# A change to a kernel

A Trainium2 kernel in Tile for eight cores. Each change is traced through the code before it is run; then its result is given, and at the end why.

## The inputs

From the reference program:

~~~python
kernel_name = 'mk_prb_d2_jaxref_r8_2739e7'
~~~

The reference program's inputs, by name, type and shape, before any split over the cores:

~~~text
L0_attn_hidden_states: bfloat16 [4, 512, 256]
L0_attn_w_qkv: bfloat16 [768, 256]
L0_attn_b_qkv: bfloat16 [768]
L0_attn_w_out: bfloat16 [256, 256]
L0_attn_b_out: bfloat16 [256]
L0_ffn_gate_weight: bfloat16 [16, 256]
L0_ffn_w_gate: bfloat16 [16, 256, 176]
L0_ffn_w_up: bfloat16 [16, 256, 176]
L0_ffn_w_down: bfloat16 [16, 176, 256]
L0_ffn_ws_gate: bfloat16 [256, 352]
L0_ffn_ws_up: bfloat16 [256, 352]
L0_ffn_ws_down: bfloat16 [352, 256]
L1_attn_w_qkv: bfloat16 [384, 256]
L1_attn_b_qkv: bfloat16 [384]
L1_attn_w_out: bfloat16 [256, 256]
L1_attn_b_out: bfloat16 [256]
L1_ffn_W1: bfloat16 [7, 256, 256]
L1_ffn_Wg: bfloat16 [7, 256, 256]
L1_ffn_W2: bfloat16 [7, 256, 256]
L1_ffn_Ws1: bfloat16 [256, 256]
L1_ffn_Wsg: bfloat16 [256, 256]
L1_ffn_Ws2: bfloat16 [256, 256]
L1_ffn_gate_w: bfloat16 [256, 7]
L1_ffn_gate_b: bfloat16 [7]
L1_ffn_biases: bfloat16 [7]
~~~

## The kernel

This version passes the check below.

~~~python
from contextlib import ExitStack
import concourse.bass as bass
from concourse import mybir
from concourse.libnrt import (
    PhysicalAddress,
    get_dma_mask_from_physical,
    logical_to_physical_core_id,
)
F32 = mybir.dt.float32
BF16 = mybir.dt.bfloat16
U8 = mybir.dt.uint8
I32 = mybir.dt.int32
F16 = mybir.dt.float16
ALU = mybir.AluOpType
ACTF = mybir.ActivationFunctionType
AX = mybir.AxisListType
ET = mybir.EngineType
GROUPS = [list(range(8))]
EPS = 1e-5
OFF = 72.0
DEN_MAX = 1.0e34
def input_shard_spec():
    return {"L0_attn_hidden_states": (("core_a", "core_b"), None, None)}
def _route(arm, rank):
    phys = logical_to_physical_core_id(arm.logical - arm.logical % 8 + rank)
    pa = PhysicalAddress.from_phys(phys)
    return pa, get_dma_mask_from_physical(arm.pa.phys, phys)
def kernel(tc, ins, outs):
    with ExitStack() as es:
        _build(tc, ins, outs, es)
def _build(tc, ins, outs, es):
    nc = tc.nc
    cst = es.enter_context(tc.sbuf_pool(name="cst", bufs=1))
    wk = es.enter_context(tc.sbuf_pool(name="wk", bufs=2))
    ps = es.enter_context(tc.psum_pool(name="ps", bufs=1))
    es.enter_context(tc.manual_schedule(engines={ET.PE, ET.DVE, ET.Activation}))
    def st(shape, dt, name):
        return cst.tile(shape, dt, name=name, tag=name)
    def psum_t(shape, dt=F32):
        return ps.tile(shape, dt, name="pt", tag="t", bufs=1)
    def psum_m(shape, dt=F32):
        return ps.tile(shape, dt, name="pm", tag="m", bufs=1)
    def psum_b(shape, dt=F32):
        return ps.tile(shape, dt, name="pb", tag="accb", bufs=1)
    def psum_s(shape, dt=F32):
        return ps.tile(shape, dt, name="pss", tag="s", bufs=2)
    mm = nc.tensor.matmul
    peer = st([128, 2, 2, 128], F16, "peer")
    gat = st([128, 7, 2, 256], BF16, "gat")
    cc = es.enter_context(tc.collective(replica_groups=GROUPS, shared_outs=[peer[:], gat[:]], sems=3))
    recv0, recv1, rv = cc.sems
    dr = es.enter_context(tc.tile_pool(name="dr", bufs=1, space=bass.MemoryType.DRAM))
    V, S, G, T = nc.vector, nc.scalar, nc.gpsimd, nc.tensor
    half = nc.sync.partition_id() % 2
    x_in = ins["L0_attn_hidden_states"]
    xa = st([128, 4, 256], BF16, "xa")
    for i, off in ((0, half * 256), (1, 256 - half * 256)):
        nc.sync.dma_start(
            out=xa[:, 2 * i : 2 * i + 2, :],
            in_=x_in[0, bass.ds(off, 256), :].rearrange("(t p) h -> p t h", p=128),
        )
    wq0 = st([128, 6, 256], BF16, "wq0")
    S.dma_start(out=wq0[:], in_=ins["L0_attn_w_qkv"].rearrange("(c p) h -> p c h", p=128))
    b0row = st([128, 128], BF16, "b0row")
    V.memset(b0row[:], 0.0)
    S.dma_start(out=b0row[0:6, :], in_=ins["L0_attn_b_qkv"].rearrange("(c p) -> c p", p=128))
    wsg = st([128, 2, 352], BF16, "wsg")
    wsu = st([128, 2, 352], BF16, "wsu")
    wsd = st([128, 3, 256], BF16, "wsd")
    nc.sync.dma_start(out=wsg[:], in_=ins["L0_ffn_ws_gate"].rearrange("(k p) f -> p k f", p=128))
    nc.sync.dma_start(out=wsu[:], in_=ins["L0_ffn_ws_up"].rearrange("(k p) f -> p k f", p=128))
    gw0 = st([16, 256], BF16, "gw0")
    nc.sync.dma_start(out=gw0[:], in_=ins["L0_ffn_gate_weight"][:, :])
    wo0 = st([128, 2, 256], BF16, "wo0")
    nc.sync.dma_start(out=wo0[:], in_=ins["L0_attn_w_out"].rearrange("(c p) h -> p c h", p=128))
    bo0 = st([128, 256], BF16, "bo0")
    nc.sync.dma_start(out=bo0[:], in_=ins["L0_attn_b_out"][:].partition_broadcast(128))
    wg = st([128, 2, 16, 176], BF16, "wg")
    wu = st([128, 2, 16, 176], BF16, "wu")
    wd = st([128, 22, 256], BF16, "wd")
    wd_v = ins["L0_ffn_w_down"].rearrange("e f h -> (e f) h").rearrange("(c p) h -> p c h", p=128)
    eb = (0, 3, 8, 12, 16)
    cb = (0, 4, 11, 16, 22)
    for i in range(4):
        e0, e1 = eb[i : i + 2]
        for dst, name in ((wg, "L0_ffn_w_gate"), (wu, "L0_ffn_w_up")):
            for k in range(2):
                nc.sync.dma_start(
                    out=dst[:, k, e0:e1, :],
                    in_=ins[name][e0:e1, 128 * k : 128 * k + 128, :].rearrange("e p f -> p e f"),
                )
        if i == 0:
            nc.sync.dma_start(
                out=wsd[:, 0:2, :], in_=ins["L0_ffn_ws_down"][0:256, :].rearrange("(c p) h -> p c h", p=128)
            )
            nc.sync.dma_start(out=wsd[0:96, 2, :], in_=ins["L0_ffn_ws_down"][256:352, :])
        c0, c1 = cb[i : i + 2]
        nc.sync.dma_start(out=wd[:, c0:c1, :], in_=wd_v[:, c0:c1, :])
        if i == 1:
            w1q = st([128, 3, 256], BF16, "w1q")
            nc.sync.dma_start(out=w1q[:], in_=ins["L1_attn_w_qkv"].rearrange("(c p) h -> p c h", p=128))
    w1o = st([128, 2, 256], BF16, "w1o")
    nc.sync.dma_start(out=w1o[:], in_=ins["L1_attn_w_out"].rearrange("(c p) h -> p c h", p=128))
    gw1 = st([128, 2, 7], BF16, "gw1")
    nc.sync.dma_start(out=gw1[:], in_=ins["L1_ffn_gate_w"].rearrange("(k p) e -> p k e", p=128))
    brow = st([128, 4, 32], BF16, "brow")
    bo1 = st([128, 256], BF16, "bo1")
    bv1 = st([128, 64], BF16, "bv1")
    gb1 = st([128, 7], BF16, "gb1")
    bs1 = st([128, 7], BF16, "bs1")
    V.memset(brow[:], 0.0)
    b1 = ins["L1_attn_b_qkv"][:]
    for a in range(2):
        nc.sync.dma_start(
            out=brow[4 * a : 4 * a + 4, :, 0:8],
            in_=b1[128 * a : 128 * a + 128].rearrange("(r j d) -> j r d", r=4, j=4),
        )
    nc.sync.dma_start(out=brow[8:10, :, 0:8], in_=b1[256:320].rearrange("(a r d) -> a r d", a=2, r=4))
    nc.sync.dma_start(out=gb1[:], in_=ins["L1_ffn_gate_b"][:].partition_broadcast(128))
    nc.sync.dma_start(out=bs1[:], in_=ins["L1_ffn_biases"][:].partition_broadcast(128))
    nc.sync.dma_start(out=bv1[:], in_=b1[320:384].partition_broadcast(128))
    W1 = st([128, 8, 2, 256], BF16, "W1")
    Wg = st([128, 8, 2, 256], BF16, "Wg")
    W2 = st([128, 8, 2, 256], BF16, "W2")
    for dst, name in ((W1, "L1_ffn_Ws1"), (Wg, "L1_ffn_Wsg"), (W2, "L1_ffn_Ws2")):
        nc.sync.dma_start(out=dst[:, 7, :, :], in_=ins[name].rearrange("(k p) f -> p k f", p=128))
    for dst, name in ((W1, "L1_ffn_W1"), (Wg, "L1_ffn_Wg"), (W2, "L1_ffn_W2")):
        nc.sync.dma_start(out=dst[:, 0:7, :, :], in_=ins[name].rearrange("e (k p) f -> p e k f", p=128))
    nc.sync.dma_start(out=bo1[:], in_=ins["L1_attn_b_out"][:].partition_broadcast(128))
    id32 = st([128, 128], F32, "id32")
    id16 = st([128, 128], F16, "id16")
    idb = st([128, 128], BF16, "idb")
    idm = st([128, 128], BF16, "idm")
    def ident(t, v):
        G.memset(t[:], 0.0)
        G.affine_select(
            out=t[:], in_=t[:], compare_op=ALU.not_equal, fill=v, base=0, pattern=[[-1, 128]], channel_multiplier=1
        )
    ident(id16, 1.0)
    ident(idb, 1.0)
    ident(id32, 1.0)
    nhalf = st([128, 2], F32, "nhalf")
    V.memset(nhalf[:], -0.5)
    ve = [st([128, 2], F32, f"ve{i}") for i in range(2)]
    col8 = st([128, 1], F32, "col8")
    Wz = st([128, 2, 128], F16, "Wz")
    V.memset(Wz[:], 0.0)
    Wz1 = st([128, 2, 128], BF16, "Wz1")
    V.memset(Wz1[:], 0.0)
    ones8 = st([128, 128], BF16, "ones8")
    V.memset(ones8[:], 0.0)
    V.memset(ones8[:].rearrange("p (r e) -> p r e", r=4)[:, :, 0:8], 1.0)
    bd = st([128, 4, 32], BF16, "bd")
    def bn(src, t, stt, i):
        V.bn_stats(stt[:, i, :], src[:, t, :])
    def rstd(i, c=slice(0, 2)):
        V.tensor_scalar(ve[i][:, c], mv[i][:, c, 1], EPS, None, ALU.add)
        G.tensor_tensor(rs[i][:, c], ve[i][:, c], nhalf[:, c], ALU.pow)
    def norm_to(dst, src, mv, rs, t, i):
        V.tensor_scalar(dst[:, t, :], src[:, t, :], mv[:, i, 0:1], rs[:, i : i + 1], ALU.subtract, ALU.mult)
    xn = st([128, 4, 256], F16, "xn")
    xn32 = st([128, 2, 256], F32, "xn32")
    xnT = st([128, 2, 512], F16, "xnT")
    xnT32 = st([128, 2, 256], F32, "xnT32")
    A = st([128, 2, 256], F16, "A")
    woT = st([128, 2, 256], BF16, "woT")
    M0 = st([128, 2, 256], F16, "M0")
    kb = st([128, 2], F32, "kb")
    rb0 = st([128, 256], F32, "rb0")
    b0c = st([128, 6], BF16, "b0c")
    gT0 = st([128, 2, 16], F32, "gT0")
    tmpT = st([128, 2, 256], F16, "tmpT")
    xr = st([128, 2, 256], F32, "xr")
    stt = [st([128, 2, 6], F32, f"stt{i}") for i in range(2)]
    mv = [st([128, 2, 2], F32, f"mv{i}") for i in range(2)]
    rs = [st([128, 2], F32, f"rs{i}") for i in range(2)]
    nmr = st([128, 2], F32, "nmr")
    pa = psum_m([128, 2, 256])
    for h1 in range(2):
        for o in range(2):
            mm(pa[:, h1, :], wq0[:, o, 128 * h1 : 128 * h1 + 128], wq0[:, 2 + o, :], start=o == 0, stop=o == 1)
    pb0 = psum_b([128, 6])
    mm(pb0[:], b0row[:], idb[:, 0:6], start=True, stop=True)
    bn(xa, 0, stt[0], 0)
    bn(xa, 1, stt[0], 1)
    V.bn_aggr(mv[0][:, 0, :], stt[0][:, 0, :])
    V.bn_aggr(mv[0][:, 1, :], stt[0][:, 1, :])
    rstd(0)
    V.tensor_reduce(col8[:], id32[:, 8::32], AX.X, ALU.add)
    bn(xa, 2, stt[1], 0)
    S.copy(A[:], pa[:])
    norm_to(xn, xa, mv[0], rs[0], 0, 0)
    norm_to(xn, xa, mv[0], rs[0], 1, 1)
    V.scalar_tensor_tensor(nmr[:], mv[0][:, :, 0], -1.0, rs[0][:], ALU.mult, ALU.mult)
    V.tensor_copy(b0c[:], pb0[:])
    for t in range(2):
        S.activation(xn32[:, t, :], xa[:, t, :], ACTF.Identity, bias=nmr[:, t : t + 1], scale=rs[0][:, t : t + 1])
    bn(xa, 3, stt[1], 1)
    V.bn_aggr(mv[1][:, 0, :], stt[1][:, 0, :])
    V.bn_aggr(mv[1][:, 1, :], stt[1][:, 1, :])
    rstd(1)
    S.preload_act_table(ACTF.Exp)
    sel = st([128, 2816], F16, "sel")
    for lo, hi in ((0, 768), (768, 1792), (1792, 2816)):
        v = sel[:, lo:hi]
        G.memset(v, 1.0)
        G.affine_select(
            out=v, in_=v, compare_op=ALU.is_ge, fill=0.0, base=lo, pattern=[[1, hi - lo]], channel_multiplier=-176
        )
        G.affine_select(
            out=v, in_=v, compare_op=ALU.is_ge, fill=0.0, base=175 - lo, pattern=[[-1, hi - lo]],
            channel_multiplier=176,
        )
    bdsel = st([128, 4, 32], BF16, "bdsel")
    G.memset(bdsel[:], 0.0)
    for r in range(4):
        G.memset(bdsel[32 * r : 32 * r + 1, r, :], 1.0)
    offc = st([128, 1], F32, "offc")
    ident(idm, 1.0 / 64)
    mpad = [st([128, 4, 128], BF16, f"mpad{i}") for i in range(2)]
    for t in mpad:
        G.memset(t[:], 0.0)
    wqp = st([128, 2, 8, 128], BF16, "wqp")
    G.memset(wqp[:], 0.0)
    wkp = st([128, 2, 2, 128], BF16, "wkp")
    G.memset(wkp[:], 0.0)
    vp = st([128, 4, 8, 9], BF16, "vp")
    G.memset(vp[:], 1.0)
    kM = st([128, 2, 4, 512], F16, "kM")
    G.memset(kM[:], 0.0)
    ksM = st([128, 2, 4, 128], F16, "ksM")
    G.memset(ksM[:], 0.0)
    def x_transposes(hv):
        pt = psum_t([128, 2, 2, 128], F16)
        for t in range(2):
            for k in range(2):
                T.transpose(pt[:, k, t, :], xn[:, 2 * hv + t, 128 * k : 128 * k + 128], id16[:])
        V.tensor_copy(xnT[:, :, 256 * hv : 256 * hv + 256], pt[:].rearrange("p k t c -> p k (t c)"))
    def transpose2(dst, src, psum, cp):
        pt = psum([128, 2, 2, 128], BF16)
        for oc in range(2):
            for k in range(2):
                T.transpose(pt[:, k, oc, :], src[:, oc, 128 * k : 128 * k + 128], idb[:])
        cp(dst[:], pt[:].rearrange("p k o c -> p k (o c)"))
    x_transposes(0)
    pkb = psum_b([128, 2])
    for h2 in range(2):
        for o in range(2):
            mm(pkb[:, h2 : h2 + 1], wq0[:, 2 + o, 128 * h2 : 128 * h2 + 128], b0c[:, o : o + 1], start=o == 0, stop=o == 1)
    V.tensor_scalar(kb[:], pkb[:], 1.0 / 16, None, ALU.mult)
    ptm = psum_m([128, 2, 256])
    for h2 in range(2):
        for h1 in range(2):
            mm(ptm[:, h2, :], A[:, h1, 128 * h2 : 128 * h2 + 128], xnT[:, h1, 0:256], start=h1 == 0, stop=h1 == 1)
    norm_to(xn, xa, mv[1], rs[1], 2, 0)
    norm_to(xn, xa, mv[1], rs[1], 3, 1)
    for h2 in range(2):
        V.tensor_scalar(tmpT[:, h2, :], ptm[:, h2, :], 1.0 / 16, kb[:, h2 : h2 + 1], ALU.mult, ALU.add)
    x_transposes(1)
    def gate_w():
        pt = psum_t([128, 2, 128])
        for qt in range(2):
            mm(pt[:, qt, :], Wz[:, qt, :], id16[:], start=True, stop=True)
        V.tensor_copy(WT0[:], pt[:].rearrange("p q c -> p (q c)"))
    def m0_mm():
        pm_ = psum_t([128, 2, 256])
        for h1 in range(2):
            for o in range(2):
                mm(pm_[:, h1, :], wq0[:, 4 + o, 128 * h1 : 128 * h1 + 128], woT[:, o, :], start=o == 0, stop=o == 1)
        S.copy(M0[:], pm_[:])
    def rb_mm():
        pb = psum_t([128, 256])
        for o in range(2):
            mm(pb[:], b0c[:, 4 + o : 5 + o].to_broadcast([128, 128]), woT[:, o, :], start=o == 0, stop=o == 1)
        V.tensor_tensor(rb0[:], pb[:], bo0[:], ALU.add)
        for t in range(2):
            G.tensor_tensor(xr[:, t, :], xa[:, t, :], rb0[:], ALU.add)
    PT0 = st([128, 4, 256], F16, "PT0")
    ctxT0 = st([128, 2, 256], F16, "ctxT0")
    def pt_trans(qt):
        pt = psum_t([128, 4, 128], F16)
        for kt in range(4):
            T.transpose(pt[:, kt, :], P0[:, qt, 128 * kt : 128 * kt + 128], id16[:])
        S.copy(PT0[:, :, 128 * qt : 128 * qt + 128], pt[:])
    def ctx_mm():
        pt = psum_t([128, 2, 256])
        for h in range(2):
            for kt in range(4):
                mm(pt[:, h, :], xn[:, kt, 128 * h : 128 * h + 128], PT0[:, kt, :], start=kt == 0, stop=kt == 3)
        S.copy(ctxT0[:], pt[:])
    def up_mm(s, wgate, wup, cols, rhs, tok):
        for which, w in ((0, wgate), (1, wup)):
            for ci, (c, n) in enumerate(cols):
                for k in range(2):
                    mm(s[0:n, which, ci, tok], w(k, c, n), rhs(k), start=k == 0, stop=k == 1)
    wgf = wg[:].rearrange("p k e f -> p k (e f)")
    wuf = wu[:].rearrange("p k e f -> p k (e f)")
    acc0 = [None, None]
    st0 = [False, False]
    pairs = {}
    def acc_of(qt):
        if acc0[qt] is None:
            acc0[qt] = ps.tile([128, 256], F32, name=f"acc0{qt}", tag=("acc", "accb")[qt], bufs=1)
        return acc0[qt]
    def att_out():
        for qt in range(2):
            for h in range(2):
                mm(acc_of(qt)[:], ctxT0[:, h, 128 * qt : 128 * qt + 128], M0[:, h, :],
                   start=not st0[qt], stop=False, skip_group_check=True)
                st0[qt] = True
    def up0(i):
        s = psum_s([128, 2, 2, 256])
        if i < 2:
            cols = [(0, 128), (128, 128)] if i == 0 else [(256, 96)]
            wa, wb_ = (lambda k, c, n: wsg[:, k, c : c + n]), (lambda k, c, n: wsu[:, k, c : c + n])
        else:
            c = 256 * (i - 2)
            cols = [(c, 128), (c + 128, 128)]
            wa, wb_ = (lambda k, c, n: wgf[:, k, c : c + n]), (lambda k, c, n: wuf[:, k, c : c + n])
        up_mm(s, wa, wb_, cols, lambda k: xnT[:, k, 0:256], slice(0, 256))
        n, nn = cols[0][1], len(cols)
        if i < 2:
            sl = wk.tile([128, 2, 256], F32, name="sl2", tag="e1th", bufs=2)
            S.activation(sl[0:n, 0:nn, :], s[0:n, 0, 0:nn, :], ACTF.Tanh, scale=0.5)
        else:
            sl = wk.tile([128, 2, 256], F16, name="sl", tag="e0sl", bufs=3)
            S.activation(sl[0:n, 0:nn, :], s[0:n, 0, 0:nn, :], ACTF.Silu)
        pairs[i] = (s, sl, n, nn)
    def t0(i):
        s, sl, n, nn = pairs[i]
        t = wk.tile([128, 2, 256], F16, name="tt", tag="e0tt", bufs=5)
        if i < 2:
            w = wk.tile([128, 2, 256], F32, name="w2", tag="e1w", bufs=2)
            V.scalar_tensor_tensor(
                w[0:n, 0:nn, :], sl[0:n, 0:nn, :], 1.0, s[0:n, 0, 0:nn, :], ALU.add, ALU.mult
            )
            sl = w
        V.tensor_tensor(t[0:n, 0:nn, :], s[0:n, 1, 0:nn, :], sl[0:n, 0:nn, :], ALU.mult)
        pairs[i] = t
    def wb0(i):
        wb = psum_m([128, 2, 256])
        for ci in range(2):
            c = 256 * (i - 2) + 128 * ci
            mm(wb[:, ci, :], sel[:, c : c + 128], WT0[:], start=True, stop=True)
        a = wk.tile([128, 2, 256], F16, name="aa", tag="e0aa", bufs=11)
        V.tensor_tensor(a[:], wb[:], pairs[i][:], ALU.mult)
        pairs[i] = a
    def down0(i, qt, last=False):
        if i == 0:
            ch = [(wsd[:, 0, :], 128), (wsd[:, 1, :], 128)]
        elif i == 1:
            ch = [(wsd[0:96, 2, :], 96)]
        else:
            ch = [(wd[:, 2 * i - 4, :], 128), (wd[:, 2 * i - 3, :], 128)]
        for ci, (w, n) in enumerate(ch):
            mm(acc_of(qt)[:], pairs[i][0:n, ci, 128 * qt : 128 * qt + 128], w,
               start=not st0[qt], stop=last and ci == len(ch) - 1, skip_group_check=True)
            st0[qt] = True
    wv1 = st([128, 2, 64], BF16, "wv1")
    bq1 = st([128, 8], F32, "bq1")
    bk1 = st([128, 2], F32, "bk1")
    w1oT = st([128, 2, 256], BF16, "w1oT")
    ones1 = st([128, 1], BF16, "ones1")
    V.memset(ones1[:], 1.0)
    gw1f = st([128, 2, 7], F32, "gw1f")
    def prep_q():
        pt = psum_t([128, 2, 3, 128], BF16)
        for k in range(2):
            for oc in range(3):
                T.transpose(pt[:, k, oc, :], w1q[:, oc, 128 * k : 128 * k + 128], idb[:])
        for k in range(2):
            for a in range(2):
                S.copy(
                    wqp[:, k, 4 * a : 4 * a + 4, :].rearrange("p j (r e) -> p j r e", r=4)[:, :, :, 0:8],
                    pt[:, k, a, :].rearrange("p (r j d) -> p j r d", r=4, j=4),
                )
            S.copy(
                wkp[:, k, :, :].rearrange("p a (r e) -> p a r e", r=4)[:, :, :, 0:8],
                pt[:, k, 2, 0:64].rearrange("p (a r d) -> p a r d", a=2, r=4),
            )
        S.copy(wv1[:], pt[:, :, 2, 64:128])
    def prep_b():
        pt = psum_t([128, 10])
        mm(pt[:], brow[:].rearrange("p r e -> p (r e)"), idb[:, 0:10], start=True, stop=True)
        V.tensor_copy(bq1[:], pt[:, 0:8])
        V.scalar_tensor_tensor(bk1[:], col8[:].to_broadcast([128, 2]), 64.0, pt[:, 8:10], ALU.mult, ALU.add)
        V.tensor_copy(gw1f[:], gw1[:])
        V.tensor_scalar(offc[:], col8[:], -OFF * 8.0 ** 0.5 / 64, None, ALU.mult)
        G.tensor_scalar(W2[:, 7, :, :], W2[:, 7, :, :], 0.5, None, ALU.mult)
    def prep_bd():
        pt = psum_t([128, 128])
        mm(pt[:], ones8[:], bdsel[:].rearrange("p r e -> p (r e)"), start=True, stop=True)
        V.tensor_copy(bd[:].rearrange("p r e -> p (r e)"), pt[:])
    up0(0)
    up0(1)
    t0(0)
    pg = psum_t([128, 2, 16], BF16)
    for k in range(2):
        T.transpose(pg[:, k, :], gw0[:, 128 * k : 128 * k + 128], idb[0:16, 0:16])
    V.tensor_copy(gT0[:], pg[:])
    p32 = psum_m([128, 2, 2, 128], F32)
    for t in range(2):
        for k in range(2):
            T.transpose(p32[:, k, t, :], xn32[:, t, 128 * k : 128 * k + 128], id32[:])
    S.copy(xnT32[:], p32[:].rearrange("p k t c -> p k (t c)"))
    P0 = st([128, 2, 512], F16, "P0")
    nm0 = st([128, 2], F32, "nm0")
    sm0 = st([128, 2], F32, "sm0")
    psc = [psum_b([128, 512]), psum_t([128, 512])]
    for qt in range(2):
        for k in range(2):
            mm(psc[qt][:], tmpT[:, k, 128 * qt : 128 * qt + 128], xnT[:, k, :], start=k == 0, stop=k == 1)
    t0(1)
    for qt in range(2):
        V.tensor_reduce(nm0[:, qt : qt + 1], psc[qt][:], AX.X, ALU.max, negate=True)
        S.activation(P0[:, qt, :], psc[qt][:], ACTF.Exp, bias=nm0[:, qt : qt + 1], accum_out=sm0[:, qt : qt + 1])
    plg = psum_m([128, 2, 16])
    for qt in range(2):
        for k in range(2):
            mm(plg[:, qt, :], xnT32[:, k, 128 * qt : 128 * qt + 128], gT0[:, k, :], start=k == 0, stop=k == 1)
    lg0 = st([128, 2, 16], F32, "lg0")
    mx0 = st([128, 2, 8], F32, "mx0")
    ng0 = st([128, 2], F32, "ng0")
    sg0 = st([128, 2], F32, "sg0")
    ex0 = st([128, 2, 16], F32, "ex0")
    Wt0 = st([128, 2, 16], F32, "Wt0")
    WT0 = st([128, 256], F16, "WT0")
    V.tensor_copy(lg0[:], plg[:])
    for qt in range(2):
        V.max(mx0[:, qt, :], lg0[:, qt, :])
    V.tensor_scalar(ng0[:], mx0[:, :, 0], -1.0, None, ALU.mult)
    for qt in range(2):
        S.activation(ex0[:, qt, :], lg0[:, qt, :], ACTF.Exp, bias=ng0[:, qt : qt + 1], accum_out=sg0[:, qt : qt + 1])
    S.preload_act_table(ACTF.Silu)
    V.reciprocal(sm0[:], sm0[:])
    for qt in range(2):
        V.tensor_scalar(P0[:, qt, :], P0[:, qt, :], sm0[:, qt : qt + 1], None, ALU.mult)
    V.reciprocal(sg0[:], sg0[:])
    for qt in range(2):
        V.scalar_tensor_tensor(Wt0[:, qt, :], lg0[:, qt, :], mx0[:, qt, 3:4], ex0[:, qt, :], ALU.is_ge, ALU.mult)
        V.tensor_scalar(Wz[:, qt, 0:16], Wt0[:, qt, :], sg0[:, qt : qt + 1], None, ALU.mult)
    NP = 13
    HOLD = 6
    def prep_sd():
        G.tensor_scalar(wsd[:, 0:2, :], wsd[:, 0:2, :], 0.5, None, ALU.mult)
        G.tensor_scalar(wsd[0:96, 2, :], wsd[0:96, 2, :], 0.5, None, ALU.mult)
    prep_sd()
    extra = {
        2: [lambda: transpose2(woT, wo0, psum_b, S.copy)],
        3: [gate_w],
        4: [lambda: pt_trans(0)],
        5: [lambda: pt_trans(1)],
        6: [m0_mm],
        7: [ctx_mm],
        8: [rb_mm, att_out],
        9: [prep_q],
        10: [prep_b],
        11: [prep_bd, lambda: transpose2(w1oT, w1o, psum_t, S.copy)],
    }
    for i in range(2, NP):
        up0(i)
        for f in extra.get(i, []):
            f()
        if i - 1 >= 3:
            wb0(i - 1)
        if i == 4:
            wb0(2)
        t0(i)
        if i == 3:
            down0(0, 0)
            down0(0, 1)
            down0(1, 0)
            down0(1, 1)
        if i == 5:
            down0(2, 0)
            down0(2, 1)
        if i - 2 >= 3:
            down0(i - 2, 0)
            if i - 2 < HOLD:
                down0(i - 2, 1)
    wb0(NP - 1)
    down0(NP - 2, 0)
    for i in range(HOLD, HOLD + 2):
        down0(i, 1)
    down0(NP - 1, 0, last=True)
    x1 = st([128, 2, 256], F32, "x1")
    y32 = st([128, 2, 256], F32, "y32")
    yT32 = st([128, 2, 2, 128], F32, "yT32")
    yT = st([128, 2, 2, 128], F16, "yT")
    qT = st([128, 2, 4, 256], F16, "qT")
    kT = st([128, 2, 512], F16, "kT")
    SC = 8.0 ** -0.5
    post = {}
    turn = [0]
    def nb(shape, dt=F32):
        turn[0] = (turn[0] + 1) % 3
        return (psum_m, psum_b, psum_t)[turn[0]](shape, dt)
    def x1_stats(t):
        V.tensor_tensor(x1[:, t, :], acc0[t][:], xr[:, t, :], ALU.add)
        bn(x1, t, stt[0], t)
        V.bn_aggr(mv[0][:, t, :], stt[0][:, t, :])
        rstd(0, slice(t, t + 1))
    def y_norm(t):
        V.tensor_scalar(y32[:, t, :], x1[:, t, :], mv[0][:, t, 0:1], rs[0][:, t : t + 1], ALU.subtract, ALU.mult)
        G.tensor_tensor(x1[:, t, :], x1[:, t, :], bo1[:], ALU.add)
    def y_trans(t, cp):
        pt = psum_m([128, 2, 128], F32)
        for k in range(2):
            T.transpose(pt[:, k, :], y32[:, t, 128 * k : 128 * k + 128], id32[:])
        cp(yT[:, t, :, :], pt[:])
        S.copy(yT32[:, t, :, :], pt[:])
    def send(t, dst, sem):
        for arm in tc.SwitchCoreId([ET.Pool], n=128):
            pa_, mask = _route(arm, (arm.logical % 8) ^ 1)
            cc.remote_dma(dst, yT[:, t, :, :], remote_sem=sem, pid=pa_.pnc, routing_id=pa_.rid, dma_engine_mask=mask)
    def q_proj(t, a, psum, eng):
        pq = psum([128, 4, 128])
        for j in range(4):
            for k in range(2):
                mm(pq[:, j, :], wqp[:, k, 4 * a + j, :], yT[:, t, k, :], start=k == 0, stop=k == 1)
        dst = qT[:, a, :, 128 * t : 128 * t + 128]
        if eng is V:
            V.tensor_tensor(dst, pq[:], bq1[:, 4 * a : 4 * a + 4].unsqueeze(2).to_broadcast([128, 4, 128]), ALU.add)
        else:
            for j in range(4):
                S.activation(dst[:, j, :], pq[:, j, :], ACTF.Identity, bias=bq1[:, 4 * a + j : 4 * a + j + 1])
    sq = st([128, 2, 512], BF16, "sq")
    nw = st([128, 2, 128], F32, "nw")
    mk = st([128, 2, 128], U8, "mk")
    ks = st([128, 2, 128], F16, "ks")
    bdm = bd[:].rearrange("p r e -> p (r e)")
    def blk(b):
        return slice(128 * b, 128 * b + 128)
    def k_mm(src, t, b, psum, eng):
        p = psum([128, 2, 128])
        for a in range(2):
            for k in range(2):
                mm(p[:, a, :], wkp[:, k, a, :], src[:, t, k, :], start=k == 0, stop=k == 1)
        for a in range(2):
            S.activation(sq[:, a, blk(b)], p[:, a, :], ACTF.Square, bias=bk1[:, a : a + 1])
        if eng is V:
            V.tensor_tensor(kT[:, :, blk(b)], p[:], bk1[:].unsqueeze(2).to_broadcast([128, 2, 128]), ALU.add)
        else:
            for a in range(2):
                S.activation(kT[:, a, blk(b)], p[:, a, :], ACTF.Identity, bias=bk1[:, a : a + 1])
    def challenge(b, psum):
        pn = psum([128, 2, 128])
        for a in range(2):
            mm(pn[:, a, :], bdm, sq[:, a, blk(b)], start=True, stop=True)
        if b == 0:
            S.copy(nw[:], pn[:])
            S.copy(ks[:], kT[:, :, blk(0)])
            return
        V.tensor_tensor(mk[:], pn[:], nw[:], ALU.is_ge)
        V.copy_predicated(ks[:], mk[:], kT[:, :, blk(b)])
        if b < 3:
            V.tensor_tensor(nw[:], pn[:], nw[:], ALU.max)
    def v_proj(src, hv, psum):
        p = psum([128, 2, 64])
        for t in range(2):
            for k in range(2):
                mm(p[:, t, :], src[:, t, k, :], wv1[:, k, :], start=k == 0, stop=k == 1)
        V.tensor_tensor(
            vp[:, 2 * hv : 2 * hv + 2, :, 0:8], p[:].rearrange("p t (g d) -> p t g d", g=8),
            bv1[:].rearrange("p (g d) -> p g d", g=8).unsqueeze(1).to_broadcast([128, 2, 8, 8]), ALU.add,
        )
    lg1 = st([128, 2, 7], F32, "lg1")
    ex1 = st([128, 2, 7], F32, "ex1")
    ng1 = st([128, 2], F32, "ng1")
    s1 = st([128, 2], F32, "s1")
    pr1 = st([128, 2, 7], F32, "pr1")
    bp1 = st([128, 2, 8], F32, "bp1")
    mx1 = st([128, 2, 8], F32, "mx1")
    w1s = st([128, 2], F32, "w1s")
    Wt1 = st([128, 2, 7], F32, "Wt1")
    G.memset(bp1[:], -1.0e30)
    def gate1_a(psum):
        plg = psum([128, 2, 8])
        for qt in range(2):
            for k in range(2):
                mm(plg[:, qt, 0:7], yT32[:, qt, k, :], gw1f[:, k, :], start=k == 0, stop=k == 1)
        V.tensor_tensor(lg1[:], plg[:, :, 0:7], gb1[:].unsqueeze(1).to_broadcast([128, 2, 7]), ALU.add)
        V.tensor_reduce(ng1[:], lg1[:], AX.X, ALU.max, negate=True)
        for qt in range(2):
            S.activation(ex1[:, qt, :], lg1[:, qt, :], ACTF.Exp, bias=ng1[:, qt : qt + 1], accum_out=s1[:, qt : qt + 1])
    def gate1_b():
        V.reciprocal(s1[:], s1[:])
        for qt in range(2):
            V.tensor_scalar(pr1[:, qt, :], ex1[:, qt, :], s1[:, qt : qt + 1], None, ALU.mult)
        V.tensor_tensor(bp1[:, :, 0:7], pr1[:], bs1[:].unsqueeze(1).to_broadcast([128, 2, 7]), ALU.add)
        for qt in range(2):
            V.max(mx1[:, qt, :], bp1[:, qt, :])
            V.scalar_tensor_tensor(
                Wt1[:, qt, :], bp1[:, qt, 0:7], mx1[:, qt, 2:3], pr1[:, qt, :], ALU.is_ge, ALU.mult,
                accum_out=w1s[:, qt : qt + 1],
            )
        V.reciprocal(w1s[:], w1s[:])
        for qt in range(2):
            V.tensor_scalar(Wz1[:, qt, 0:7], Wt1[:, qt, :], w1s[:, qt : qt + 1], 0.5, ALU.mult, ALU.mult)
    started = [False]
    accs = [None]
    tt1 = {}
    def tt_of(e):
        if e not in tt1:
            tt1[e] = wk.tile([128, 2, 256], BF16, name="tt1", tag="e0aa", bufs=11)
        return tt1[e]
    ups = {}
    WT1 = st([8, 256], BF16, "WT1")
    WB1 = st([128, 7, 256], BF16, "WB1")
    def up1_mm(e, toks):
        if e not in ups:
            ups[e] = psum_s([128, 2, 2, 256])
        for t in toks:
            up_mm(
                ups[e], lambda k, c, n: W1[:, e, k, c : c + n], lambda k, c, n: Wg[:, e, k, c : c + n],
                [(0, 128), (128, 128)], (lambda k: yT[:, :, k, :]) if t is None else (lambda k: yT[:, t, k, :]),
                slice(0, 256) if t is None else slice(128 * t, 128 * t + 128),
            )
    def act1(e):
        s = ups[e]
        sl = wk.tile([128, 2, 256], F32, name="th", tag="e1th", bufs=2)
        S.activation(sl[:], s[:, 0, :, :], ACTF.Silu)
        V.scalar_tensor_tensor(tt_of(e)[:], sl[:], 2.0, s[:, 1, :, :], ALU.mult, ALU.mult)
    def half1(n, e, ci):
        s = nb([128, 2, 256])
        for which, wt in ((0, W1), (1, Wg)):
            for k in range(2):
                mm(s[:, which, :], wt[:, e, k, 128 * ci : 128 * ci + 128], yT[:, :, k, :], start=k == 0, stop=k == 1)
        def rest():
            th = wk.tile([128, 256], F32, name="thh", tag="e1thh", bufs=2)
            w = wk.tile([128, 256], F32, name="wh", tag="e1wh", bufs=2)
            S.activation(th[:], s[:, 0, :], ACTF.Tanh, scale=0.5)
            V.scalar_tensor_tensor(w[:], th[:], 1.0, s[:, 0, :], ALU.add, ALU.mult)
            V.tensor_tensor(tt_of(e)[:, ci, :], s[:, 1, :], w[:], ALU.mult)
            if ci == 1:
                mul1(e)
        post.setdefault(n + 1, []).append(rest)
    def wb1(psum):
        pt = psum([128, 2, 128])
        for qt in range(2):
            mm(pt[:, qt, :], Wz1[:, qt, :], idb[:], start=True, stop=True)
        V.tensor_copy(WT1[:], pt[0:8, :, :].rearrange("p q c -> p (q c)"))
        wdr = dr.tile([8, 256], BF16, name="wdr")
        nc.sync.dma_start(out=wdr[:], in_=WT1[:])
        nc.sync.dma_start(
            out=WB1[:].rearrange("p e t -> p (e t)"),
            in_=wdr[0:7, :].rearrange("e t -> (e t)").partition_broadcast(128),
        )
    a1s = {}
    def mul1(e):
        if e < 7:
            G.tensor_tensor(tt1[e][:], tt1[e][:], WB1[:, e, :].unsqueeze(1).to_broadcast([128, 2, 256]), ALU.mult)
        a1s[e] = tt1[e][:]
    def down1(e, last=False):
        if accs[0] is None:
            accs[0] = ps.tile([128, 2, 256], F32, name="acc1", tag="acc", bufs=1)
        for ci in range(2):
            for qt in range(2):
                mm(accs[0][:, qt, :], a1s[e][:, ci, 128 * qt : 128 * qt + 128], W2[:, e, ci, :],
                   start=not started[0], stop=last and ci == 1 and qt == 1, skip_group_check=True)
                started[0] = True
    units = [(0, 0), (0, 1), (1, 0), (1, 1)]
    PTs = {}
    sps = {}
    avs = {}
    ctx1 = st([128, 2, 256], F16, "ctx1")
    ctxT = st([128, 2, 2, 128], F16, "ctxT")
    rcs = st([128, 8, 2, 4], F32, "rcs")
    rm = st([128, 2], F32, "rm")
    xo = st([128, 2, 256], BF16, "xo")
    def max_first(r):
        p = nb([128, 4, 128])
        for j in range(4):
            mm(p[:, j, :], qT[32 * r : 32 * r + 32, 0, j, 0:128], ks[32 * r : 32 * r + 32, 0, :], start=True, stop=True)
        V.tensor_reduce(mpad[0][:, :, 32 * r + 8], p[:], AX.X, ALU.max, negate=True)
    def max_part(u, j):
        qt, a = units[u]
        p = nb([128, 4, 128])
        mm(p[:], qT[:, a, j, 128 * qt : 128 * qt + 128], ksM[:, a, :, :], start=True, stop=True)
        V.tensor_reduce(mpad[u % 2][:, j, 8::32], p[:], AX.X, ALU.max, negate=True)
    def mask_k(hv, rs_):
        for r in rs_:
            pr = slice(32 * r, 32 * r + 32)
            G.tensor_copy(kM[pr, :, r, 256 * hv : 256 * hv + 256], kT[pr, :, 256 * hv : 256 * hv + 256])
    def mask_ks():
        for r in range(4):
            pr = slice(32 * r, 32 * r + 32)
            G.tensor_copy(ksM[pr, :, r, :], ks[pr, :, :])
    def shift_add(u, pr, off):
        qt, a = units[u]
        pt = nb([128, 4, 128])
        for j in range(4):
            mm(pt[:, j, :], mpad[u % 2][:, j, :], idm[:], start=True, stop=True)
        qv = qT[pr, a, :, 128 * qt : 128 * qt + 128]
        if off:
            V.scalar_tensor_tensor(qv, pt[pr], offc[pr, 0:1], qv, ALU.add, ALU.add)
        else:
            V.tensor_tensor(qv, pt[pr], qv, ALU.add)
    def st_mm(n):
        st_, kt = divmod(n, 4)
        u, rp = divmod(st_, 2)
        qt, a = units[u]
        if kt == 0:
            PTs[st_] = wk.tile([128, 4, 2, 4, 128], BF16, name="PT", tag="PT", bufs=2)
        p = psum_s([128, 2, 512])
        for ri in range(2):
            r = 2 * rp + ri
            pr = slice(64 * rp, 64 * rp + 64) if u == 0 else slice(0, 128)
            mm(p[:, ri, :], kM[pr, a, r, blk(kt)], qT[pr, a, :, 128 * qt : 128 * qt + 128], start=True, stop=True)
        sps[n] = p
    def exp(n):
        S.activation(
            PTs[n // 4][:, n % 4, :, :, :], sps.pop(n)[:].rearrange("p r (j q) -> p r j q", j=4), ACTF.Exp, scale=SC
        )
    def av(s, ri):
        u, rp = divmod(s, 2)
        a = units[u][1]
        if ri == 0:
            avs[s] = nb([128, 2, 4, 9])
        for j in range(4):
            for kt in range(4):
                mm(avs[s][:, ri, j, :], PTs[s][:, kt, ri, j, :], vp[:, kt, 4 * a + 2 * rp + ri, :],
                   start=kt == 0, stop=kt == 3)
    def av_fin(s):
        u, rp = divmod(s, 2)
        qt, a = units[u]
        pt = avs.pop(s)
        rc = rcs[:, s, :, :]
        V.reciprocal(rc, pt[:, :, :, 8])
        g0 = 4 * a + 2 * rp
        dst = ctx1[:, qt, 32 * g0 : 32 * g0 + 64].rearrange("p (r j d) -> p r j d", r=2, j=4)
        V.tensor_tensor(dst, pt[:, :, :, 0:8], rc.unsqueeze(3).to_broadcast([128, 2, 4, 8]), ALU.mult)
    def warm(n):
        p = ps.tile([128, 512], F32, name="wrm", tag="acc", bufs=1)
        for i in range(n):
            mm(p[:], idb[:], W1[:, 7, :, :], start=True, stop=True)
    def moe_add():
        for qt in range(2):
            V.tensor_tensor(x1[:, qt, :], accs[0][:, qt, :], x1[:, qt, :], ALU.add)
    po = {}
    def out_t(qt):
        pt = nb([128, 2, 128], F16)
        for k in range(2):
            T.transpose(pt[:, k, :], ctx1[:, qt, 128 * k : 128 * k + 128], id16[:])
        V.tensor_copy(ctxT[:, qt, :, :], pt[:])
    def out_mm(qt):
        po[qt] = nb([128, 256])
        for k in range(2):
            mm(po[qt][:], ctxT[:, qt, k, :], w1oT[:, k, :], start=k == 0, stop=k == 1)
    def out_add(qt):
        V.tensor_tensor(xo[:, qt, :], po.pop(qt)[:], x1[:, qt, :], ALU.add)
    x1_stats(0)
    for i in range(HOLD + 2, NP):
        down0(i, 1, last=i == NP - 1)
    y_norm(0)
    y_trans(0, S.copy)
    send(0, peer[:, 0, :, :], recv0)
    x1_stats(1)
    k_mm(yT, 0, 0, psum_b, S)
    q_proj(0, 0, psum_t, S)
    warm(1)
    y_norm(1)
    y_trans(1, V.tensor_copy)
    send(1, peer[:, 1, :, :], recv1)
    cc.wait_inc(recv0, 16, acquire=[peer[:, 0, :, :]])
    cc.wait_inc(recv1, 16, acquire=[peer[:, 1, :, :]])
    challenge(0, psum_b)
    k_mm(yT, 1, 1, psum_t, V)
    mask_k(0, range(4))
    challenge(1, psum_b)
    up1_mm(7, [None])
    act1(7)
    k_mm(peer, 0, 2, psum_m, V)
    v_proj(yT, 0, psum_t)
    challenge(2, psum_b)
    up1_mm(0, [None])
    k_mm(peer, 1, 3, psum_m, V)
    challenge(3, psum_b)
    mask_k(1, range(2))
    mask_ks()
    mask_k(1, range(2, 4))
    act1(0)
    S.preload_act_table(ACTF.Exp)
    warm(2)
    max_first(0)
    max_first(1)
    q_proj(0, 1, nb, S)
    warm(2)
    shift_add(0, slice(0, 64), True)
    warm(2)
    v_proj(peer, 1, nb)
    mul1(7)
    allp = slice(0, 128)
    fill = {
        0: [lambda n: max_first(2), lambda n: max_first(3)],
        1: [lambda n: shift_add(0, slice(64, 128), True), lambda n: gate1_a(nb)],
        2: [lambda n: max_part(1, 0), lambda n: gate1_b()],
        3: [lambda n: max_part(1, 1), lambda n: wb1(nb), lambda n: mul1(0)],
        4: [lambda n: max_part(1, 2), lambda n: down1(7)],
        5: [lambda n: max_part(1, 3), lambda n: q_proj(1, 0, nb, V)],
        6: [lambda n: shift_add(1, allp, True)],
        7: [lambda n: q_proj(1, 1, nb, V)],
        8: [lambda n: max_part(2, 0), lambda n: half1(n, 1, 0)],
        9: [lambda n: max_part(2, 1)],
        10: [lambda n: half1(n, 1, 1)],
        11: [lambda n: max_part(2, 2)],
        12: [lambda n: max_part(2, 3), lambda n: half1(n, 2, 0)],
        13: [lambda n: shift_add(2, allp, True)],
        14: [lambda n: half1(n, 2, 1)],
        15: [lambda n: half1(n, 3, 0)],
        16: [lambda n: max_part(3, 0), lambda n: down1(0)],
        17: [lambda n: half1(n, 3, 1)],
        18: [lambda n: max_part(3, 1), lambda n: down1(1)],
        19: [lambda n: half1(n, 4, 0)],
        20: [lambda n: max_part(3, 2)],
        21: [lambda n: half1(n, 4, 1), lambda n: max_part(3, 3)],
        22: [lambda n: shift_add(3, allp, True), lambda n: down1(2)],
        23: [lambda n: half1(n, 5, 0)],
        24: [lambda n: half1(n, 5, 1), lambda n: down1(3)],
        25: [lambda n: out_t(0)],
        26: [lambda n: half1(n, 6, 0)],
        27: [lambda n: half1(n, 6, 1), lambda n: down1(4)],
        28: [lambda n: down1(5)],
        30: [lambda n: out_mm(0)],
        31: [lambda n: down1(6, last=True), lambda n: moe_add(), lambda n: out_add(0)],
    }
    st_mm(0)
    for n in range(32):
        exp(n)
        if n < 31:
            st_mm(n + 1)
        for f in post.get(n, []):
            f()
        if n >= 4 and n % 4 in (1, 2):
            av(n // 4 - 1, n % 4 - 1)
            if n % 4 == 2:
                av_fin(n // 4 - 1)
        for f in fill.get(n, []):
            f(n)
        if n == 31:
            V.tensor_reduce(rm[:, 0:1], rcs[:, 0:7, :, :].rearrange("p s r j -> p (s r j)"), AX.X, ALU.min)
    av(7, 0)
    av(7, 1)
    av_fin(7)
    out_t(1)
    f01 = st([128, 2], BF16, "f01")
    fi = st([1, 1], I32, "fi")
    V.tensor_reduce(rm[:, 1:2], rcs[:, 7, :, :].rearrange("p r j -> p (r j)"), AX.X, ALU.min)
    V.tensor_scalar(f01[:], rm[:], 1.0 / DEN_MAX, None, ALU.is_lt)
    pf = nb([1, 2])
    mm(pf[:], ones1[:], f01[:], start=True, stop=True)
    out_mm(1)
    with nc.allow_low_precision("counts of at most 256"):
        V.tensor_reduce(fi[:], pf[:], AX.X, ALU.add)
    out_add(1)
    bad = nc.values_load(
        fi[:], engines=(ET.PE, ET.DVE, ET.Activation, ET.Pool, ET.SP), min_val=0, max_val=256
    )
    with tc.If(bad > 0, preferred_fallthrough_block=False):
        for u in range(4):
            qt, a = units[u]
            for r in range(4):
                for jp in range(2):
                    p = psum_s([128, 2, 512])
                    for ji in range(2):
                        j = 2 * jp + ji
                        mm(p[:, ji, :], qT[32 * r : 32 * r + 32, a, j, 128 * qt : 128 * qt + 128],
                           kT[32 * r : 32 * r + 32, a, :], start=True, stop=True)
                    V.tensor_reduce(mpad[u % 2][:, 2 * jp : 2 * jp + 2, 32 * r + 8], p[:], AX.X, ALU.max, negate=True)
            shift_add(u, allp, False)
            for s in (2 * u, 2 * u + 1):
                for n in range(4 * s, 4 * s + 4):
                    st_mm(n)
                    exp(n)
                av(s, 0)
                av(s, 1)
                av_fin(s)
            if u % 2:
                out_t(qt)
                out_mm(qt)
                out_add(qt)
    ov = outs[0].rearrange("b s h -> (b s) h").rearrange("(r t p) h -> p r t h", t=2, p=128)
    for arm in tc.SwitchCoreId([ET.Pool, ET.SP], n=128):
        r = arm.logical % 8
        if r == 0:
            cc.wait_entry_barrier(synchronizes=[gat[:]])
            nc.sync.dma_start(out=ov[:, 0, :, :], in_=xo[:])
            n = 0
            for o in range(1, 8):
                src = logical_to_physical_core_id(arm.logical + o)
                n += bin(get_dma_mask_from_physical(src, arm.pa.phys)).count("1")
            cc.wait_inc(rv, n, acquire=[gat[:]])
            nc.sync.dma_start(out=ov[:, 1:8, :, :], in_=gat[:])
        else:
            pa_, mask = _route(arm, 0)
            cc.remote_dma(gat[:, r - 1, :, :], xo[:], remote_sem=rv, pid=pa_.pnc, routing_id=pa_.rid, dma_engine_mask=mask)
~~~

## The check

Each version is built for the chip and then run in the instruction-level simulator with its race detector on. The run must end, and the outputs must be finite and agree with the reference within bounds. A version can fail by a data race, a semaphore race, a deadlock, NaN or inf, wrong values, a read of memory that it has not written, or a refusal by the build. The simulator fills memory that was never written with NaN and refuses most reads of bytes that still belong to an earlier tile. Tile gives a tile its slot at its first write; tiles of one tag take their slots in the order in which the code first writes them, while other ready work may be reordered; a deadlock over slots is found when the kernel is built. The race detector takes semaphore waits and drains, with what follows from them, as order. Queue order serves between TensorE's matmuls and transposes, except in the row-tile case below; on another engine it does not order a compute instruction's write after an earlier compute instruction's read, whatever the distance. It also counts as data races, when nothing orders them, two engines on one PSUM bank and 32-partition quadrant, reads included; two matmuls from different row tiles of one tiling mode into one bank and quadrant; and two Pool instructions in which different Q7 cores both read or both write the same 16 partitions, the cores being counted from each operand's start partition. A wait on an engine's compute instruction covers its earlier compute instructions. Most reads of SBUF or PSUM bytes last written under another tensor's name are refused, padding included.

## Change 1, to the kernel above

~~~diff
--- before.py
+++ after.py
@@ -227,9 +227,7 @@
     vp = st([128, 4, 8, 9], BF16, "vp")
     G.memset(vp[:], 1.0)
     kM = st([128, 2, 4, 512], F16, "kM")
-    G.memset(kM[:], 0.0)
     ksM = st([128, 2, 4, 128], F16, "ksM")
-    G.memset(ksM[:], 0.0)
     def x_transposes(hv):
         pt = psum_t([128, 2, 2, 128], F16)
         for t in range(2):
@@ -386,7 +384,6 @@
         V.scalar_tensor_tensor(bk1[:], col8[:].to_broadcast([128, 2]), 64.0, pt[:, 8:10], ALU.mult, ALU.add)
         V.tensor_copy(gw1f[:], gw1[:])
         V.tensor_scalar(offc[:], col8[:], -OFF * 8.0 ** 0.5 / 64, None, ALU.mult)
-        G.tensor_scalar(W2[:, 7, :, :], W2[:, 7, :, :], 0.5, None, ALU.mult)
     def prep_bd():
         pt = psum_t([128, 128])
         mm(pt[:], ones8[:], bdsel[:].rearrange("p r e -> p (r e)"), start=True, stop=True)
@@ -448,7 +445,7 @@
     extra = {
         2: [lambda: transpose2(woT, wo0, psum_b, S.copy)],
         3: [gate_w],
-        4: [lambda: pt_trans(0)],
+        4: [lambda: pt_trans(0), lambda: G.memset(kM[:], 0.0), lambda: G.memset(ksM[:], 0.0)],
         5: [lambda: pt_trans(1)],
         6: [m0_mm],
         7: [ctx_mm],
@@ -574,13 +571,16 @@
     w1s = st([128, 2], F32, "w1s")
     Wt1 = st([128, 2, 7], F32, "Wt1")
     G.memset(bp1[:], -1.0e30)
-    def gate1_a(psum):
-        plg = psum([128, 2, 8])
-        for qt in range(2):
-            for k in range(2):
-                mm(plg[:, qt, 0:7], yT32[:, qt, k, :], gw1f[:, k, :], start=k == 0, stop=k == 1)
-        V.tensor_tensor(lg1[:], plg[:, :, 0:7], gb1[:].unsqueeze(1).to_broadcast([128, 2, 7]), ALU.add)
+    lgp = []
+    def gate1_mm(qt, psum):
+        if qt == 0:
+            lgp.append(psum([128, 2, 8]))
+        for k in range(2):
+            mm(lgp[0][:, qt, 0:7], yT32[:, qt, k, :], gw1f[:, k, :], start=k == 0, stop=k == 1)
+    def gate1_lg():
+        V.tensor_tensor(lg1[:], lgp[0][:, :, 0:7], gb1[:].unsqueeze(1).to_broadcast([128, 2, 7]), ALU.add)
         V.tensor_reduce(ng1[:], lg1[:], AX.X, ALU.max, negate=True)
+    def gate1_exp():
         for qt in range(2):
             S.activation(ex1[:, qt, :], lg1[:, qt, :], ACTF.Exp, bias=ng1[:, qt : qt + 1], accum_out=s1[:, qt : qt + 1])
     def gate1_b():
@@ -588,12 +588,15 @@
         for qt in range(2):
             V.tensor_scalar(pr1[:, qt, :], ex1[:, qt, :], s1[:, qt : qt + 1], None, ALU.mult)
         V.tensor_tensor(bp1[:, :, 0:7], pr1[:], bs1[:].unsqueeze(1).to_broadcast([128, 2, 7]), ALU.add)
+    def gate1_c():
         for qt in range(2):
             V.max(mx1[:, qt, :], bp1[:, qt, :])
+        for qt in range(2):
             V.scalar_tensor_tensor(
                 Wt1[:, qt, :], bp1[:, qt, 0:7], mx1[:, qt, 2:3], pr1[:, qt, :], ALU.is_ge, ALU.mult,
                 accum_out=w1s[:, qt : qt + 1],
             )
+    def gate1_d():
         V.reciprocal(w1s[:], w1s[:])
         for qt in range(2):
             V.tensor_scalar(Wz1[:, qt, 0:7], Wt1[:, qt, :], w1s[:, qt : qt + 1], 0.5, ALU.mult, ALU.mult)
@@ -618,9 +621,11 @@
             )
     def act1(e):
         s = ups[e]
-        sl = wk.tile([128, 2, 256], F32, name="th", tag="e1th", bufs=2)
+        sl = wk.tile([128, 2, 256], BF16, name="sl7", tag="sl7", bufs=1)
+        up = wk.tile([128, 2, 256], BF16, name="up7", tag="up7", bufs=1)
         S.activation(sl[:], s[:, 0, :, :], ACTF.Silu)
-        V.scalar_tensor_tensor(tt_of(e)[:], sl[:], 2.0, s[:, 1, :, :], ALU.mult, ALU.mult)
+        S.copy(up[:], s[:, 1, :, :])
+        G.tensor_tensor(tt_of(e)[:], sl[:], up[:], ALU.mult)
     def half1(n, e, ci):
         s = nb([128, 2, 256])
         for which, wt in ((0, W1), (1, Wg)):
@@ -767,60 +772,61 @@
     challenge(0, psum_b)
     k_mm(yT, 1, 1, psum_t, V)
     mask_k(0, range(4))
+    k_mm(peer, 0, 2, psum_m, V)
     challenge(1, psum_b)
+    challenge(2, psum_t)
     up1_mm(7, [None])
-    act1(7)
-    k_mm(peer, 0, 2, psum_m, V)
-    v_proj(yT, 0, psum_t)
-    challenge(2, psum_b)
-    up1_mm(0, [None])
     k_mm(peer, 1, 3, psum_m, V)
     challenge(3, psum_b)
+    act1(7)
+    S.preload_act_table(ACTF.Exp)
     mask_k(1, range(2))
     mask_ks()
     mask_k(1, range(2, 4))
-    act1(0)
-    S.preload_act_table(ACTF.Exp)
-    warm(2)
+    gate1_mm(0, psum_t)
+    gate1_mm(1, None)
+    gate1_lg()
     max_first(0)
     max_first(1)
-    q_proj(0, 1, nb, S)
+    gate1_exp()
+    q_proj(0, 1, psum_t, S)
     warm(2)
     shift_add(0, slice(0, 64), True)
-    warm(2)
-    v_proj(peer, 1, nb)
+    v_proj(yT, 0, psum_t)
+    v_proj(peer, 1, psum_t)
+    warm(1)
     mul1(7)
     allp = slice(0, 128)
     fill = {
-        0: [lambda n: max_first(2), lambda n: max_first(3)],
-        1: [lambda n: shift_add(0, slice(64, 128), True), lambda n: gate1_a(nb)],
-        2: [lambda n: max_part(1, 0), lambda n: gate1_b()],
-        3: [lambda n: max_part(1, 1), lambda n: wb1(nb), lambda n: mul1(0)],
-        4: [lambda n: max_part(1, 2), lambda n: down1(7)],
-        5: [lambda n: max_part(1, 3), lambda n: q_proj(1, 0, nb, V)],
-        6: [lambda n: shift_add(1, allp, True)],
-        7: [lambda n: q_proj(1, 1, nb, V)],
-        8: [lambda n: max_part(2, 0), lambda n: half1(n, 1, 0)],
-        9: [lambda n: max_part(2, 1)],
-        10: [lambda n: half1(n, 1, 1)],
-        11: [lambda n: max_part(2, 2)],
-        12: [lambda n: max_part(2, 3), lambda n: half1(n, 2, 0)],
-        13: [lambda n: shift_add(2, allp, True)],
-        14: [lambda n: half1(n, 2, 1)],
-        15: [lambda n: half1(n, 3, 0)],
-        16: [lambda n: max_part(3, 0), lambda n: down1(0)],
-        17: [lambda n: half1(n, 3, 1)],
-        18: [lambda n: max_part(3, 1), lambda n: down1(1)],
-        19: [lambda n: half1(n, 4, 0)],
-        20: [lambda n: max_part(3, 2)],
-        21: [lambda n: half1(n, 4, 1), lambda n: max_part(3, 3)],
-        22: [lambda n: shift_add(3, allp, True), lambda n: down1(2)],
-        23: [lambda n: half1(n, 5, 0)],
-        24: [lambda n: half1(n, 5, 1), lambda n: down1(3)],
-        25: [lambda n: out_t(0)],
-        26: [lambda n: half1(n, 6, 0)],
+        0: [lambda n: max_first(2), lambda n: max_first(3), lambda n: warm(2)],
+        1: [lambda n: shift_add(0, slice(64, 128), True), lambda n: warm(2)],
+        2: [lambda n: max_part(1, 0), lambda n: gate1_b(), lambda n: warm(1)],
+        3: [lambda n: max_part(1, 1), lambda n: gate1_c(), lambda n: warm(1)],
+        4: [lambda n: max_part(1, 2), lambda n: gate1_d(), lambda n: q_proj(1, 0, nb, V)],
+        5: [lambda n: max_part(1, 3), lambda n: down1(7)],
+        6: [lambda n: shift_add(1, allp, True), lambda n: wb1(nb)],
+        7: [lambda n: q_proj(1, 1, nb, V), lambda n: half1(n, 0, 0)],
+        8: [lambda n: max_part(2, 0)],
+        9: [lambda n: half1(n, 0, 1)],
+        10: [lambda n: max_part(2, 1)],
+        11: [lambda n: half1(n, 1, 0)],
+        12: [lambda n: max_part(2, 2), lambda n: max_part(2, 3)],
+        13: [lambda n: half1(n, 1, 1)],
+        14: [lambda n: shift_add(2, allp, True)],
+        15: [lambda n: half1(n, 2, 0)],
+        16: [lambda n: max_part(3, 0), lambda n: half1(n, 2, 1)],
+        17: [lambda n: down1(0)],
+        18: [lambda n: max_part(3, 1), lambda n: half1(n, 3, 0)],
+        19: [lambda n: down1(1)],
+        20: [lambda n: max_part(3, 2), lambda n: half1(n, 3, 1)],
+        21: [lambda n: max_part(3, 3)],
+        22: [lambda n: shift_add(3, allp, True), lambda n: half1(n, 4, 0)],
+        23: [lambda n: half1(n, 4, 1), lambda n: down1(2)],
+        24: [lambda n: half1(n, 5, 0)],
+        25: [lambda n: half1(n, 5, 1), lambda n: down1(3)],
+        26: [lambda n: half1(n, 6, 0), lambda n: out_t(0)],
         27: [lambda n: half1(n, 6, 1), lambda n: down1(4)],
-        28: [lambda n: down1(5)],
+        29: [lambda n: down1(5)],
         30: [lambda n: out_mm(0)],
         31: [lambda n: down1(6, last=True), lambda n: moe_add(), lambda n: out_add(0)],
     }
~~~

### Trace

1. The hunks in order.
 - `G.memset(kM[:], 0.0)` and `G.memset(ksM[:], 0.0)` move from the early setup into `extra[4]`.
 - The halving of `W2[:, 7, :, :]` in `prep_b` goes.
 - `gate1_a` splits into `gate1_mm`, `gate1_lg` and `gate1_exp`. `gate1_b` splits into `gate1_b`, `gate1_c` and `gate1_d`. The PSUM tile passes through the list `lgp`.
 - `act1` writes two new BF16 tiles (tags `sl7` and `up7`, bufs 1) and multiplies on Pool.
 - The calls around `challenge` are reordered, and `up1_mm(0)` and `act1(0)` go.
 - The `fill` table is rewritten: expert 0 goes through `half1`, and more `warm` calls appear.

2. Is each byte of `kM` and `ksM` written before it is read? The memsets stand in the loop at i = 4. The first masked write is `mask_k(0, range(4))`, after both sends, and the first reads are `max_part(1, 0)` for `ksM` and `st_mm(0)` for `kM`. Zeros, then diagonal blocks, then reads: the code order is right.

3. Are memset and masked copies ordered on Pool? `kM[32:64]` is zeroed by cores 2 and 3, counted from partition 0, but copied by cores 0 and 1, counted from partition 32. The Trainium skill says consecutive Pool instructions are no barrier between Q7 cores, so a wait is needed.
 A chain supplies one. After the memset, Pool runs `G.tensor_tensor(rs[i][:, c], ..., ALU.pow)` from `rstd(0, slice(t, t + 1))`, which depends on the finished layer 0. DVE's `y_norm` waits for that `rs`, PE transposes `y32`, `k_mm` follows, and ACT or DVE writes `kT`. `mask_k` waits for `kT`. A wait on the pow covers the earlier memset. The memsets have no inputs, so they become ready long before the pow. Ordered.

4. Is the new Pool product legal and ordered?
 - `G.tensor_tensor(tt_of(e)[:], sl[:], up[:], ALU.mult)` has only SBUF operands, so the ban on PSUM for GpSimd is kept. PSUM is read by `S.activation` and `S.copy`, both ACT.
 - `sl` and `up` are written whole, [128, 2, 256], before the product.
 - Neighbours on Pool are `mask_k(0)` before and `mask_k(1)` after. Those touch `kM` and `kT`; the product touches `sl7`, `up7` and a slot of `e0aa`. No byte is shared, so neither two cores' writes nor two cores' reads meet on the same data.

5. Does the scale of expert 7 still agree? Before: 2·silu·up times W2/2. Now: silu·up times W2. The same product, with extra BF16 roundings of `sl` and `up` ahead of a result that was BF16 already. For experts 0 to 6, `half1` gives (tanh + 1)·g·up = 2·silu·up, and `gate1_d` multiplies the weights by 0.5. Expert 0 formerly had the factor 2.0 in `act1`; in `half1` it has the same factor. Values agree.

6. Gate order. `gate1_mm(0, psum_t)` appends the tile, and `gate1_mm(1, None)` uses `lgp[0]`. Columns 0 to 6 of each qt are written and `gate1_lg` reads 0:7, so nothing unwritten is read. The second group's start clears bits in that bank, but the first group has already finished accumulating. `ng1` precedes `gate1_exp`; `s1` precedes `gate1_b` at n = 2; then c at 3, d at 4 and `wb1` at 6. The first `mul1(0)` runs in `post[10]`, after `WB1`'s DMA in code. Complete.

7. PSUM slots before the loop, one bank per tag:
 - t: `k_mm` block 1, `challenge(2)`, `lgp`, `max_first(1)`, `q_proj(0,1)`, and two `v_proj`.
 - m: `k_mm` block 2, `k_mm` block 3, then `shift_add`.
 - b: challenges 0, 1 and 3, then `max_first(0)`.
 Each tile's last reader stands before the next tile's first write. `lgp` is read by `gate1_lg` before `max_first(1)` takes t.

8. Slots in the loop. `nb` rotates b, t, m, starting at b after `shift_add` took m.
 - n = 0: b, t. n = 1: m. n = 2: b. n = 3: t. n = 4: m, b.
 - n = 5: `av(0,0)` takes t, `max_part(1,3)` m. n = 6: `av_fin(0)` frees t, then `shift_add` b and `wb1` t. n = 7: `q_proj` m, `half1(0,0)` b. n = 8: `post` frees b, then t.
 - n = 9: av m, half b. n = 10: both freed, t. n = 11: m. n = 12: b, t. n = 13: av m, half b. n = 14: t. n = 15: m.
 - n = 16: b, t. n = 17: av m. n = 18: b, t. n = 20: m, b. n = 21: av t, `max_part` m. n = 22: av freed, b, then `half1(4,0)` t. n = 23: m. n = 24: b.
 - n = 25: av t, half m. n = 26: b, `out_t` t. n = 27: m. n = 29: av b. n = 30: `out_mm(0)` t. After n = 31: av m, `out_t(1)` b, `pf` t, `out_mm(1)` m.
 No live `half1`, `av` or `po` tile loses its slot to a tile written before its reader. No slot cycle appears.

9. Attention dependences. `shift_add(1)` at n = 6 precedes `st_mm(8)`, issued at 7. `shift_add(2)` at 14 precedes `st_mm(16)` at 15. `shift_add(3)` at 22 precedes `st_mm(24)` at 23. The four `max_part` calls of each unit finish earlier (5, 12, 21). `q_proj(1,0)` at 4 and `q_proj(1,1)` at 7 precede units 2 and 3. `vp` is filled before `av` at n = 5.

10. Experts. Last `mul1` by `down1`: 0: 10/17, 1: 14/19, 2: 17/23, 3: 21/25, 4: 24/27, 5: 26/29, 6: 28/31. `accs[0]` takes tag `acc` at n = 5, after the last `warm` at 3. `start` is true once, and `stop` comes with expert 6.

11. Row tiles. `max_first(0)` and `max_first(2)` share b with different 32-row tiles. Between them lies the DVE `tensor_reduce`, on which the slot handover waits. `max_first(1)` and `(3)` on t are separated likewise, and `warm` uses all 128 rows in `acc`.

12. Tables. Silu runs in `act1(7)`, then `preload_act_table(ACTF.Exp)`, then Exp and Tanh, which the skill puts in one set. No Silu follows.

13. Space. Growth is 2048 bytes. The constants come to roughly 156600 and `wk` to 48128 (4096 + 3072 + 5120 + 4096 + 11264 + 4096 + 16384), about 204700 before. With the growth it is about 206800, plus some hundreds for padding, against about 208 KiB. Over 5 KiB remain, so it fits.

14. Weighing. No fault was followed to an end. The riskiest new access is the moved `kM` memset against `mask_k` on other Q7 cores, closed by the pow in `rstd`, for which DVE waits before `kT` exists. Next comes the Pool product in `act1`, whose inputs ACT writes before it. The forecast is a pass.

Verdict before the run: it passes the check (chance of passing: 83 in 100).

### Result

The version passed the check.

## Why change 1 passed

A near version deadlocked:

~~~text
concourse.bass_interp.DeadlockException: Deadlock detected!
Tile pt_1159 (needed by I-1160, InstMatmult from kernel.py::679) is waiting for a slot of tag 't' of pool 'ps' (bufs=1); all of that tag's slots are held by pt_1148.
If the tiles on a line above must be live at the same time, raise bufs= for their tag or give some of them another tag.
Core 0, ins I-1161, InstMatmult from kernel.py::679 deadlocked waiting for instruction I-1160, InstMatmult from kernel.py::679 to start in instruction I-1161
Core 0, ins I-1162, InstMatmult from kernel.py::679 deadlocked waiting for instruction I-1160, InstMatmult from kernel.py::679 to start in instruction I-1162
[cut]
~~~

From that version to this one:

~~~diff
--- before.py
+++ after.py
@@ -786,7 +786,7 @@
     gate1_mm(0, psum_t)
     gate1_mm(1, None)
+    gate1_lg()
     max_first(0)
     max_first(1)
-    gate1_lg()
     gate1_exp()
     q_proj(0, 1, psum_t, S)
~~~

The tightest place is tag `t`, with `bufs=1`. `gate1_mm(0, psum_t)` puts the `lgp` tile there. `max_first(0)` is the first `nb` call and takes `psum_b`; `max_first(1)` is the second and takes `psum_t`, so it needs the bank that `lgp` holds. `gate1_lg()` is the last reader of `lgp`, and it stands before both `max_first` calls.

The near version had `gate1_lg()` after `max_first(1)`. PE, DVE and Activation are under `manual_schedule`, so DVE keeps code order. The first matmul of `max_first(1)` waited for the slot. The slot could be freed only after the `tensor_tensor` of `gate1_lg`, which stood on DVE behind the `tensor_reduce` of `max_first(1)`, and that reduce waited for the matmuls. The message shows the slot end of this: `pt_1159` waits for tag 't', held by `pt_1148`. The numbers fit `lgp` and the `max_first(1)` tile: between 1148 and 1159 there is room for exactly the four gate matmuls, the tile, four matmuls and reduce of `max_first(0)`. I-1160 to I-1162 are then matmuls of `max_first(1)`. The DVE end of the cycle is not in the printed part.

The deciding rule, from the message and the code: with one slot per tag, the last reader of a tile must come, in its engine's order, before any instruction that waits for the tag's next tile. The build found the near version's cycle, so that version gives no program for a chip.

The trace in hindsight. The forecast was right. Step 7 decided it: "`lgp` is read by `gate1_lg` before `max_first(1)` takes t" names the very order that the near version lacks. Step 14 ranked the `kM` memset as the riskiest access instead, which the near version's message does not concern. The end of step 4 is false in its reasoning: the check asks whether different Q7 cores both read or both write the same 16 partitions, not whether bytes are shared. The `mask_k` copies on partitions 32 to 63 run on cores 0 and 1, while the product in `act1` runs there on cores 2 and 3, and the step names no wait between them. The run reported no race there, but the trace does not show why. The recount agrees on the `nb` rotation in step 8, the `down1` and `mul1` trips in step 10, and the 48128 bytes of `wk` in step 13. Step 3 rested on a guess that the scheduler places the memsets ahead of the pow, since Pool is outside `manual_schedule`; step 13 guessed the padding. The pass settles for the build that the space suffices; no chip run is shown.

To carry over. When a helper that fills and reads a PSUM tile is split into separate calls, find the next tile of the same `bufs=1` tag, following the `nb` rotation. Check that the last read stands, in its engine's fixed order, before anything that waits for that next tile.
